# A change to a kernel

A Trainium2 kernel in raw Bass. Each change is traced through the code before it is run; then its result is given, and at the end why.

## The inputs

From the reference program:

~~~python
kernel_name = 'mk_perceiver_d1_seqx_r2_57d936'
~~~

The reference program's inputs, by name, type and shape:

~~~text
x: float32 [1, 512, 1024]
ctx_2048: float32 [1, 8192, 1024]
mask_BxSx4224_bf0: bool [1, 512, 2112]
L0_xattn_wq: float32 [1024, 1024]
L0_xattn_wk: float32 [1024, 1024]
L0_xattn_wv: float32 [1024, 1024]
L0_xattn_wo: float32 [1024, 1024]
L0_attn_Wq: float32 [1024, 1024]
L0_attn_bq: float32 [1024]
L0_attn_Wk: float32 [1024, 1024]
L0_attn_bk: float32 [1024]
L0_attn_Wv: float32 [1024, 1024]
L0_attn_bv: float32 [1024]
L0_ffn_ln_gamma: float32 [1024]
L0_ffn_ln_beta: float32 [1024]
L0_ffn_spline_bases: float32 [64, 16, 16]
L0_ffn_spline_slopes: float32 [64, 16, 16]
L0_ffn_output_scale: float32 [64]
~~~

## The kernel

This version passes the check below. Parts that the changes do not touch are left out, as marked.

~~~python
from contextlib import ExitStack
import concourse.bass as bass
from concourse import mybir
F32 = mybir.dt.float32
F32R = mybir.dt.float32r
ALU = mybir.AluOpType
ACT = mybir.ActivationFunctionType
X = mybir.AxisListType.X
P = 128
T = 512
D = 1024
NT = T // P
NC = D // P
KV = 8192
NB = KV // T
HALF = 512
HEADS = 16
HD = D // HEADS
TOPK = 62
TILES = 64
CLUSTERS = 8
SLICE = D // TILES
# ... lines 23 to 30 left out
WQ, WK, WV = 0, 4, 8
# ... lines 32 to 35 left out
WO = V15 + 2
SV, SQ, SK = WO + 4, WO + 8, WO + 12
T_X = 0
T_P = 8
T_O = T_P + 4 * (NB + 1)
T_Y = T_O + 8
A_Q, A_K, A_V, A_O, A_SV, A_SQ, A_SK = (8 * n for n in range(7))
# ... lines 43 to 48 stand in the diff
    def link(self, ins):
        self.n += 1
        ins.then_inc(self.sem, 1)
        self.eng.wait_ge(self.sem, self.n)
def program(nc, x_in, k_in, v_in, wq, wk, wv, wo, sv, sq, sk, bq, bk, bv, gamma, beta, bases, slopes, scale, out):
    with ExitStack() as ctx:
        def sb(name, shape, dt=F32):
            return ctx.enter_context(nc.sbuf_tensor(name, shape, dt))
        def sem(name):
            return ctx.enter_context(nc.semaphore(name))
        psum = ctx.enter_context(nc.psum_tensor("psum", [P, 8, 512], F32))
        xT = sb("xT", [P, 2, NC, T], F32R)
        qT = sb("qT", [P, 2, NC, T], F32R)
        slot = sb("slot", [P, 4, 2, 2048], F32R)
        klo = sb("klo", [P, NC, T], F32R)
        xres = sb("xres", [P, NT, D])
        oacc = sb("oacc", [P, NT, D])
# ... lines 66 to 72 stand in the diff
        top8 = sb("top8", [HEADS, 8])
        bqc = sb("bqc", [P, NC])
        bkc = sb("bkc", [P, NC])
        steps = sb("steps", [P, GRID])
        stat = sb("stat", [P, NT, 2, 6])
        mv = sb("mv", [P, NT, 2])
        var = sb("var", [P, NT])
        rs0 = sb("rs0", [P, NT])
        rsq = sb("rsq", [P, NT, 3])
# ... lines 82 to 96 left out
        tsc = sb("tsc", [P, TILES])
# ... lines 98 to 101 left out
        slo = sb("slo", [TILES, 3, SLICE])
        pT = xT[:, :, 0:4, :]
        pT_last = xT[:, :, 4:8, :]
        oT = qT
        qa = slot[:, 2:4].rearrange("p s h n -> p (s h n)").rearrange("p (h t) -> p h t", h=HEADS)
        qstack = qT[:].rearrange("p s c t -> p (s c) t")
        kstack = qa
        val = oacc
        qf = prob[:, 0:2]
# ... lines 111 to 117 stand in the diff
        local = slot[0:HEADS, 0, 0, 1536:2048]
        spread = slot[0:TILES, 1, 1, D:2 * D]
        ssign = slot[:, 0, 1, D:2 * D]
        signs = slot[:, 1, 0, 0:D]
        ones = slot[0:TILES, 1, 0, D:D + P]
        onehot = slot[:, 1, 1, 0:NT * TILES].rearrange("p (i t) -> p i t", i=NT)
        gam = raw[:, 0, 0:D]
        bet = raw[:, 0, D:2 * D]
# ... lines 126 to 135 left out
        x_full = [sem(f"x_full{t}") for t in range(NT)]
        raw_full = [sem(f"raw_full{s}") for s in range(2)]
        consts_full = sem("consts_full")
        tables_full = sem("tables_full")
        bv_full = sem("bv_full")
        affine_full = sem("affine_full")
        piece_hi, piece_lo = sem("piece_hi"), sem("piece_lo")
        half_used = sem("half_used")
        ln_var, ln_pow, ln_ready, xn_ready = sem("ln_var"), sem("ln_pow"), sem("ln_ready"), sem("xn_ready")
        t_full, t_hi, t_lo = sem("t_full"), sem("t_hi"), sem("t_lo")
        proj_ready, proj_hi, proj_out = sem("proj_ready"), sem("proj_hi"), sem("proj_out")
        s_ready, row_max, bias_ready = sem("s_ready"), sem("row_max"), sem("bias_ready")
        prev_kept, p_ready, alpha_ready = sem("prev_kept"), sem("p_ready"), sem("alpha_ready")
        alpha_taken, l_scaled, l_done = sem("alpha_taken"), sem("l_scaled"), sem("l_done")
        pv_ready, o_done = sem("pv_ready"), sem("o_done")
        state_zero = sem("state_zero")
        consts_ready = sem("consts_ready")
        pool_step = sem("pool_step")
# ... lines 154 to 159 stand in the diff
        ht_full, ht_out, ho_ready, ho_taken = sem("ht_full"), sem("ht_out"), sem("ho_ready"), sem("ho_taken")
        spread_ready, ssign_full, ssign_ready = sem("spread_ready"), sem("ssign_full"), sem("ssign_ready")
        xln_ready, base_ready = sem("xln_ready"), sem("base_ready")
        xff_ready, gamma_done = sem("xff_ready"), sem("gamma_done")
        xf_ready, sign_ready = sem("xf_ready"), sem("sign_ready")
        mm_ready, mm_full, mm_taken = sem("mm_ready"), sem("mm_full"), sem("mm_taken")
        wide_ready = sem("wide_ready")
        gath_ready, rows_picked, picked = sem("gath_ready"), sem("rows_picked"), sem("picked")
        tile_done, stored = [sem(f"tile_done{i}") for i in range(NT)], sem("stored")
# ... lines 169 to 175 left out
        def vrows(s0, kt, h, dh):
            at = (kt % 2) * D + dh * HALF
            return slot[:, s0 + kt // 2, h, at:at + HALF]
        def consumed(eng, m):
            kind, i = divmod(m, 4)
            if kind in (0, 1, 5, 6):
                eng.wait_ge(proj_ready, 8 * kind + 2 * (i + 1))
            elif i % 2:
                eng.wait_ge(proj_ready, 8 * kind + 2 * (i + 1))
            else:
                eng.wait_ge(half_used, 2 * (kind - 2) + i // 2 + 1)
        @block.sync
        def _(sp):
            def piece(par, src):
                sp.dma_start(raw[:, par, :], src).then_inc(raw_full[par], 16)
            def weight(n, w, i):
                if n >= 2:
                    sp.wait_ge(piece_lo, n - 1)
                piece(n % 2, w[i])
            for t in range(NT):
                sp.dma_start(xres[:, t, :], x_in[t * P:(t + 1) * P, :]).then_inc(x_full[t], 16)
# ... lines 197 to 199 left out
            sp.dma_start(bkc[:], bk).then_inc(consts_full, 16)
# ... lines 201 to 209 left out
            def keys(n_lo, b):
                for i in range(2):
                    sp.wait_ge(piece_lo, n_lo + i)
                    piece(i, k_in[b, i] if isinstance(b, int) else k_in[bass.ds(b, 1), i].rearrange("b p n -> (b p) n"))
            def values(n_lo, b):
                for i in range(2):
                    sp.wait_ge(piece_lo, n_lo + i)
# ... lines 217 to 235 left out
            sp.wait_ge(piece_lo, SK + 4)
            sp.dma_start(gam, gamma.partition_broadcast(P)).then_inc(affine_full, 16)
            sp.dma_start(bet, beta.partition_broadcast(P)).then_inc(affine_full, 16)
            for i in (0, 1, 2, 3):
                sp.wait_ge(tile_done[i], 1)
                sp.dma_start(out[i * P:(i + 1) * P, :], xres[:, i, :]).then_inc(stored, 16)
            sp.wait_ge(stored, 16 * NT)
        @block.gpsimd
        def _(pool):
            chain = Tally(pool, pool_step)
            chain.link(nc.gpsimd.memset(ident[:], 0.0))
            nc.gpsimd.affine_select(out=ident[:], in_=ident[:], compare_op=ALU.not_equal, fill=1.0, base=0,
                                    pattern=[[-1, P]], channel_multiplier=1).then_inc(consts_ready, 1)
            nc.gpsimd.memset(power[:], -0.5).then_inc(consts_ready, 1)
            def rsqrt(k, n):
# ... lines 251 to 277 stand in the diff
            nc.gpsimd.memset(o32[:, 0:320], FAR)
            nc.gpsimd.memset(o32[:, 320:576], 0.0)
            nc.gpsimd.memset(o32[:, 576:896], FAR).then_inc(outside_ready, 1)
            pool.wait_ge(outside_ready, 1)
            def flags(u):
                i, h = divmod(u, HEADS)
# ... lines 284 to 287 left out
                nc.gpsimd.tensor_scalar(flag[0:HEADS, u % FLAGS, :], local[:, i * P:(i + 1) * P].bitcast(F32),
                                        ident[0:HEADS, h:h + 1], 1.0, ALU.mult, ALU.mult).then_inc(flag_ready, 1)
                pool.wait_ge(flag_ready, u + 1)
            def affine(i):
# ... lines 292 to 294 left out
                nc.gpsimd.tensor_tensor(xff, xff, gam, ALU.mult).then_inc(gamma_done, 1)
                pool.wait_ge(gamma_done, i + 1)
                nc.gpsimd.tensor_tensor(xff, xff, bet, ALU.add).then_inc(xf_ready, 1)
                pool.wait_ge(xf_ready, i + 1)
            def base(i):
                pool.wait_ge(xln_ready, i + 1)
                nc.gpsimd.tensor_tensor(xres[:, i, :], xres[:, i, :], xln, ALU.add).then_inc(base_ready, 1)
# ... lines 302 to 320 left out
            for i in range(2):
                pool.wait_ge(wide_ready, i + 1)
                nc.gpsimd.tensor_tensor(xres[:, i, :], xres[:, i, :], wide[i], ALU.add).then_inc(tile_done[i], 1)
                pool.wait_ge(tile_done[i], 1)
        @block.scalar
        def _(act):
            def split(par, full, dst):
                act.wait_ge(raw_full[par], full)
                nc.scalar.copy(dst, raw[:, par, :]).then_inc(piece_hi, 1)
            def weight(n, s, used=None):
                if used is not None:
                    consumed(act, used - 1)
                split(n % 2, 16 * (n // 2 + 1), slot[:, s, 0, :])
            def natural(e, dst, t, hf, bank0=4, ring=2):
                act.wait_ge(t_full, e + 1)
                nc.scalar.copy(dst[:, 0, 4 * hf:4 * hf + 4, t * P:(t + 1) * P],
                               psum[:, bank0 + e % ring, :].rearrange("p (c t) -> p c t", c=4)).then_inc(t_hi, 1)
            def normalise(k, t):
                act.wait_ge(ln_ready, k + 1)
                nc.scalar.activation(oacc[:, t, :], xres[:, t, :], ACT.Identity, bias=rsq[:, t, 0:1],
                                     scale=rsq[:, t, 2:3]).then_inc(xn_ready, 1)
            for t in range(NT + 1):
                if t < NT:
                    normalise(t, t)
# ... lines 345 to 352 stand in the diff
                nc.scalar.copy(dst, psum[:, bank_of(a), :]).then_inc(proj_hi, 1)
            for j in range(4):
                for m in range(2):
                    hi_of(A_Q + 2 * j + m, qT[:, 0, 2 * j + m, :])
                n = WQ + j + 2
# ... lines 358 to 375 left out
            def v_self(eh, t):
                act.wait_ge(proj_ready, A_V + 4 * eh + t + 1)
                nc.scalar.copy(vrows(2, t, 0, eh), psum[:, 4 * (1 - eh) + t, :]).then_inc(proj_hi, 1)
            def turn(e, kt, dst=pT):
                act.wait_ge(t_full, e + 1)
                nc.scalar.copy(dst[:, 0, kt, :], psum[:, 4 + kt % 2, :]).then_inc(t_hi, 1)
# ... lines 382 to 437 left out
            def q_hi(j):
                act.wait_ge(f_ready, j + 1)
                nc.scalar.copy(qstack[0:HD, 2 * j, :], qf[0:HD, j % 2, :])
                nc.scalar.copy(qstack[HD:P, 2 * j + 1, :], qf[HD:P, j % 2, :]).then_inc(fh_ready, 1)
            def k_hi(j):
                act.wait_ge(f_ready, NC + j + 1)
                nc.scalar.copy(kstack[0:HD, 2 * j, :], qf[0:HD, j % 2, :])
                nc.scalar.copy(kstack[HD:P, 2 * j + 1, :], qf[HD:P, j % 2, :]).then_inc(fh_ready, 1)
                nc.scalar.copy(kstack[HD:P, 2 * j, :], qf[0:HD, j % 2, :])
                nc.scalar.copy(kstack[0:HD, 2 * j + 1, :], qf[HD:P, j % 2, :]).then_inc(f_lo, 1)
            for i in range(4):
                weight(SQ + i, (2 + i) % 4, 16 + i + 1)
            for j in range(NC):
# ... lines 451 to 467 stand in the diff
                    act.wait_ge(ho_taken, 2 * (u // HEADS - 1))
                nc.scalar.activation(hprob[u % 3][:], psum[:, u % 3, :], ACT.Exp, bias=hbias[:, u % 4:u % 4 + 1],
                                     scale=S_SCALE, accum_out=hsum[:, (u // HEADS) % 2, u % HEADS:u % HEADS + 1]
                                     ).then_inc(hp_ready, 1)
            def head_turn(u):
# ... lines 473 to 475 left out
                nc.scalar.copy(hpT[:, u % 2, :], psum[:, 3, :]).then_inc(ht_out, 1)
            def sign(i):
                act.wait_ge(xf_ready, i + 1)
                nc.scalar.activation(signs, xff, ACT.Sign).then_inc(sign_ready, 1)
# ... lines 480 to 485 stand in the diff
                    head_exp(u)
                if u == 9:
                    act.wait_ge(ssign_full, 1)
                    nc.scalar.copy(ssign, psum[:, 6:8, :].rearrange("p a t -> p (a t)")).then_inc(ssign_ready, 1)
            sign(NT - 1)
        @block.vector
        def _(dve):
            chain = Tally(dve, dve_step)
            V = nc.vector
            def split_lo(n, par, dst, hi):
                dve.wait_ge(piece_hi, n + 1)
                V.tensor_tensor(dst, raw[:, par, :], hi.bitcast(F32), ALU.subtract).then_inc(piece_lo, 1)
            def weight(n, s):
                split_lo(n, n % 2, slot[:, s, 1, :], slot[:, s, 0, :])
# ... lines 500 to 502 left out
            def variance(n):
                dve.wait_ge(dve_step, chain.n)
                chain.link(V.bn_aggr(mv[:, n, :], stat[:, n].rearrange("p g s -> p (g s)")))
                V.tensor_scalar(var[:, n:n + 1], mv[:, n, 1:2], EPS, None, ALU.add).then_inc(ln_var, 1)
            def stats(src, n):
                for g in range(2):
                    half_stats(src, n, g)
                variance(n)
            def root(k, n):
                dve.wait_ge(ln_pow, k + 1)
                a, b, c = (rsq[:, n, m:m + 1] for m in range(3))
                chain.link(V.scalar_tensor_tensor(out=a, in0=rs0[:, n:n + 1], scalar=var[:, n:n + 1],
# ... lines 515 to 528 stand in the diff
                at = (4 * hf, 4 * hf + 4)
                V.tensor_tensor(dst[:, 1, at[0]:at[1], t * P:(t + 1) * P],
                                psum[:, bank0 + e % ring, :].rearrange("p (c t) -> p c t", c=4),
                                dst[:, 0, at[0]:at[1], t * P:(t + 1) * P].bitcast(F32),
                                ALU.subtract).then_inc(t_lo, 1)
            V.memset(nbias[:], BIG)
            V.memset(lsum[:], 0.0)
            for g in range(GRID):
# ... lines 537 to 554 stand in the diff
                V.tensor_tensor(dst, psum[:, bank_of(a), :], hi.bitcast(F32), ALU.subtract).then_inc(proj_out, 1)
            for j in range(4):
                for m in range(2):
                    lo_of(A_Q + 2 * j + m, qT[:, 1, 2 * j + m, :], qT[:, 0, 2 * j + m, :])
                weight(WQ + j + 2, j % 2)
            dve.wait_ge(t_full, T_X + 8)
# ... lines 561 to 565 left out
            def row_bias(u, q, j, first=False):
                dve.wait_ge(s_ready, u + 1)
                V.tensor_reduce(rmax[:, q:q + 1], psum[:, q, :], X, ALU.max).then_inc(row_max, 1)
# ... lines 569 to 575 left out
            def row_sums(j):
                dve.wait_ge(alpha_ready, 4 * (j + 1))
                V.tensor_tensor(lsum[:], lsum[:], alpha[:], ALU.mult).then_inc(l_scaled, 1)
                dve.wait_ge(l_scaled, j + 1)
                V.tensor_tensor(lsum[:], lsum[:], rsum[:], ALU.add).then_inc(l_done, 1)
            def v_self(eh, t):
                dve.wait_ge(proj_hi, A_V + 4 * eh + t + 1)
                V.tensor_tensor(vrows(2, t, 1, eh), psum[:, 4 * (1 - eh) + t, :], vrows(2, t, 0, eh).bitcast(F32),
                                ALU.subtract).then_inc(proj_out, 1)
            def out_add(j, g):
                dh, q = divmod(g, NT)
                dve.wait_ge(pv_ready, 8 * j + g + 1)
                o = oacc[:, q, dh * HALF:(dh + 1) * HALF]
                V.scalar_tensor_tensor(out=o, in0=o, scalar=alpha_o[:, q:q + 1], in1=psum[:, 6 + g % 2, :],
                                       op0=ALU.mult, op1=ALU.add).then_inc(o_done, 1)
            def turn_lo(e, kt, dst=pT):
                dve.wait_ge(t_hi, e + 1)
                V.tensor_tensor(dst[:, 1, kt, :], psum[:, 4 + kt % 2, :], dst[:, 0, kt, :].bitcast(F32),
                                ALU.subtract).then_inc(t_lo, 1)
# ... lines 595 to 673 left out
            def residual(eh, t):
                dve.wait_ge(proj_ready, A_O + 4 * eh + t + 1)
                r = xres[:, t, eh * HALF:(eh + 1) * HALF]
                V.scalar_tensor_tensor(out=r, in0=psum[:, 4 * eh + t, :], scalar=linv[:, t:t + 1], in1=r,
                                       op0=ALU.mult, op1=ALU.add).then_inc(proj_out, 1)
            for t in range(NT):
                residual(0, t)
            dve.wait_ge(proj_out, A_O + NT)
            for t in range(NT):
                half_stats(xres[:, t, :], t, 0)
            for i in range(2):
                weight(SV + i, (2 + i) % 4)
            dve.wait_ge(t_full, T_Y)
            for t in range(NT + 2):
                if t < NT:
                    residual(1, t)
# ... lines 690 to 697 stand in the diff
            for i in range(2, 4):
                weight(SV + i, (2 + i) % 4)
            dve.wait_ge(tables_full, 48)
            chain.link(V.tensor_reduce(slo[:, 0, :], tables[:, 1, :].rearrange("p (j g) -> p j g", j=SLICE), X,
                                       ALU.add))
            V.tensor_scalar(slo[:, 1, :], slo[:, 0, :], 0.0, None, ALU.is_gt)
            chain.link(V.tensor_scalar(slo[:, 2, :], slo[:, 0, :], 0.0, None, ALU.is_lt))
            chain.link(V.tensor_tensor(slo[:, 1, :], slo[:, 1, :], slo[:, 2, :], ALU.subtract))
            dve.wait_ge(bv_full, 16)
            def values(eh, t):
                dve.wait_ge(proj_ready, A_SV + 4 * eh + t + 1)
                V.tensor_tensor(val[:, t, eh * HALF:(eh + 1) * HALF], psum[:, 4 * (1 - eh) + t, :],
                                bvb[:, eh * HALF:(eh + 1) * HALF], ALU.add).then_inc(proj_out, 1)
# ... lines 711 to 716 left out
            dve.wait_ge(proj_out, A_SQ)
            weight(SQ + 3, 1)
            def biased(j, a, bias):
                dve.wait_ge(proj_ready, a + 1)
                if j >= 2:
                    dve.wait_ge(f_lo_of[j - 2][0], f_lo_of[j - 2][1])
                    if j - 2 < NC:
                        dve.wait_ge(sq_ready, j - 1)
                V.tensor_scalar(qf[:, j % 2, :], psum[:, 6 + j % 2, :], bias, None,
                                ALU.add).then_inc(f_ready, 1)
                dve.wait_ge(f_ready, j + 1)
            f_lo_of = [(fh_ready, j + 1) for j in range(NC)] + [(f_lo, j + 1) for j in range(NC)]
            def q_lo(j):
                biased(j, A_SQ + j, bqc[:, j:j + 1])
                dve.wait_ge(fh_ready, j + 1)
                V.tensor_tensor(qstack[HD:P, 2 * j, :], qf[0:HD, j % 2, :], qstack[0:HD, 2 * j, :].bitcast(F32),
# ... lines 733 to 740 stand in the diff
                V.tensor_tensor(klo[HD:P, j, :], qf[HD:P, j % 2, :], kstack[HD:P, 2 * j + 1, :].bitcast(F32),
                                ALU.subtract).then_inc(proj_out, 1)
            dve.wait_ge(consts_full, 32)
            for j in range(NC):
                q_lo(j)
                if j in (5, 7):
                    weight(SK + (j - 5) // 2, (j - 5) // 2)
            def top_round(r):
                chain.link(V.max(out=top8[:], in_=norms))
# ... lines 750 to 774 stand in the diff
                if u >= 4:
                    dve.wait_ge(hp_ready, u - 3)
                V.tensor_scalar(hbias[:, u % 4:u % 4 + 1], hmax[:, u % 2:u % 2 + 1], -S_SCALE, None,
                                ALU.mult).then_inc(hbias_ready, 1)
            def heads_out(i, hf):
                dve.wait_ge(ho_ready, HEADS * i + 8 * hf + 8)
                chain.link(V.reciprocal(hinv[:], hsum[:, i % 2, 8 * hf:8 * hf + 8]))
# ... lines 782 to 788 left out
                V.tensor_tensor(r, r, tmp, ALU.add).then_inc(ho_taken, 1)
                dve.wait_ge(ho_taken, 2 * i + hf + 1)
            def route(i, step):
# ... lines 792 to 801 left out
                elif step == 2:
                    normalise(xres[:, i, :], xln, k, n, xln_ready)
                elif step == 3:
                    dve.wait_ge(xln_ready, i + 1)
                    stats(xln, n + 1)
                elif step == 4:
# ... lines 808 to 814 stand in the diff
                                           op1=ALU.add).then_inc(xf_ready, 1)
                elif step == 6:
                    dve.wait_ge(sign_ready, i + 1)
                    if i == 0:
                        dve.wait_ge(ssign_ready, 1)
                    chain.link(V.tensor_tensor(signs, signs.bitcast(F32), ssign.bitcast(F32), ALU.mult))
# ... lines 821 to 845 left out
                elif step == 12:
# ... lines 847 to 853 left out
                    V.scalar_tensor_tensor(out=mmx[:, 1, :], in0=oh32, scalar=small[:, 3:4], in1=tsc[:],
                                           op0=ALU.mult, op1=ALU.subtract).then_inc(mm_ready, 1)
            def extremes(i):
                dve.wait_ge(mm_full, i + 1)
                bank = psum[0:TILES, turn_bank(i), :]
                V.tensor_reduce(tmm[:, 0, i:i + 1], bank[:, P:2 * P], X, ALU.min)
                V.tensor_reduce(tmm[:, 1, i:i + 1], bank[:, 2 * P:3 * P], X, ALU.max)
                V.tensor_copy(ohT[:, i, :], bank[:, 0:P]).then_inc(mm_taken, 1)
            beside = {4: (1,), 5: (2,), 6: (3,), 7: (4,), 13: (6,), 14: (7,), 15: (8,)}
# ... lines 863 to 869 stand in the diff
                    dve.wait_ge(ho_taken, 2 * i + 1)
                    route(i, 0)
                if i >= 1:
                    if h == 3:
                        heads_out(i - 1, 1)
                    for step in beside.get(h, ()):
# ... lines 876 to 928 left out
            for i in range(NT):
                t3 = [P, TILES, SLICE]
                V.tensor_tensor(wide[i].rearrange("p (t j) -> p t j", t=TILES),
                                onehot[:, i, :].bitcast(F32).unsqueeze(2).to_broadcast(t3),
                                u[:, i, :].unsqueeze(1).to_broadcast(t3), ALU.mult).then_inc(wide_ready, 1)
                if i >= 2:
                    dve.wait_ge(wide_ready, i + 1)
                    V.tensor_tensor(xres[:, i, :], xres[:, i, :], wide[i], ALU.add).then_inc(tile_done[i], 1)
        @block.tensor
        def _(pe):
            def mm3(dst, st, mov, first, last):
                for n, (a, c) in enumerate(((0, 0), (0, 1), (1, 0))):
                    ins = nc.tensor.matmul(dst, st(a), mov(c), start=first and n == 0, stop=last and n == 2)
                return ins
            def natural(e, src, t, hf, bank0=4, ring=2):
                if ring == 2:
                    pe.wait_ge(t_lo, e - 1)
                for c in range(4):
                    at = (4 * hf + c) * P
                    ins = nc.tensor.transpose(psum[:, bank0 + e % ring, c * P:(c + 1) * P], src[:, t, at:at + P],
                                              ident[:])
                ins.then_inc(t_full, 1)
            pe.wait_ge(consts_ready, 1)
            for t in range(NT):
# ... lines 953 to 965 stand in the diff
                    if side:
                        side(a)
            def rows(n, s, dh, bank0, src, ready):
                pe.wait_ge(piece_lo, n + 1)
                w = wrows(s)
# ... lines 971 to 976 stand in the diff
                        ins.then_inc(proj_ready, 1)
                if dh == 0:
                    ins.then_inc(half_used, 1)
            pe.wait_ge(t_lo, 8)
            for j in range(4):
                columns(WQ + j, j % 2, A_Q + 2 * j, lambda a: pe.wait_ge(proj_out, a - 1) if a >= 2 else None)
            for j in range(4):
                columns(WK + j, j % 2, A_K + 2 * j, lambda a: pe.wait_ge(proj_out, a - 1))
            def scores(u, q, s0):
                for c in range(NC):
                    ins = mm3(psum[:, q, :], lambda h: qT[:, h, c, q * P:(q + 1) * P], lambda h: kchunk(s0, c, h),
                              c == 0, c == NC - 1)
                ins.then_inc(s_ready, 1)
            def own_values(t, eh, dh):
                if eh == 0 and dh == 0 and t == 2:
                    pe.wait_ge(proj_out, A_V)
# ... lines 993 to 996 left out
            def turn(e, kt):
                pe.wait_ge(t_lo, e - 1)
                for q in range(NT):
                    ins = nc.tensor.transpose(psum[:, 4 + kt % 2, q * P:(q + 1) * P],
                                              prob[:, q, kt * P:(kt + 1) * P], ident[:])
                ins.then_inc(t_full, 1)
            rows(WV, 0, 0, 4, xT, lambda t: own_values(t, 0, 0))
            pe.wait_ge(proj_out, A_V)
# ... lines 1005 to 1008 left out
            pe.wait_ge(proj_out, A_V + 4)
            rows(WV + 3, 1, 1, 0, xT, lambda t: own_values(t, 1, 1))
            turn(T_P + 3, 3)
            def with_values(j, g, s0, free, src=pT):
                dh, q = divmod(g, NT)
                if free is not None:
                    pe.wait_ge(o_done, free)
                for kt in range(4):
                    ins = mm3(psum[:, 6 + g % 2, :], lambda h: src[:, h, kt, q * P:(q + 1) * P],
                              lambda h: vrows(s0, kt, h, dh), kt == 0, kt == 3)
                ins.then_inc(pv_ready, 1)
# ... lines 1020 to 1022 left out
            for q in range(NT):
                pe.wait_ge(piece_lo, K0 + 2)
                pe.wait_ge(proj_out, A_V + 4 + q + 1)
# ... lines 1026 to 1028 left out
            def block_scores(b, keys_lo):
                pe.wait_ge(piece_lo, keys_lo)
# ... lines 1031 to 1039 left out
            with pe.Fori(1, NB - 1) as b:
                block_scores(b, LOOP0 + 4 * (b - 1))
                pe.wait_ge(piece_lo, LOOP0 + 4 * (b - 1) + 2)
# ... lines 1043 to 1045 left out
            pe.wait_ge(piece_lo, V14 + 2)
# ... lines 1047 to 1053 left out
            pe.wait_ge(piece_lo, V15 + 2)
# ... lines 1055 to 1059 left out
            def wo_ready(t, eh, dh):
                if eh == 0 and dh == 0:
                    if t == 0:
                        pe.wait_ge(t_lo, T_O + 4)
                    if t >= 1:
                        q = t - 1
                        pe.wait_ge(o_done, 8 * NB + 4 + q + 1)
                        natural(T_O + 4 + q, oacc, q, 1)
                if eh == 0 and dh == 1 and t == 0:
                    pe.wait_ge(o_done, 8 * NB + 8)
                    natural(T_O + 7, oacc, 3, 1)
                if eh == 0 and dh == 1:
                    pe.wait_ge(t_lo, T_O + 5 + t)
# ... lines 1073 to 1080 stand in the diff
                    pe.wait_ge(proj_out, A_O + 4)
                for hf in range(2):
                    natural(T_Y + 2 * t + hf, oacc, t, hf, 0)
            for eh in range(2):
                for dh in range(2):
                    i = 2 * eh + dh
                    rows(WO + i, (2 + i) % 4, dh, 4 * eh, oT, lambda t: wo_ready(t, eh, dh))
            def sv_ready(t, eh, dh):
                if eh == 0 and dh == 0:
# ... lines 1090 to 1092 left out
                    pe.wait_ge(proj_out, A_O + 4 + t + 1)
            for eh in range(2):
                for dh in range(2):
                    i = 2 * eh + dh
                    rows(SV + i, (2 + i) % 4, dh, 4 * (1 - eh), xT, lambda t: sv_ready(t, eh, dh))
            def norm(j):
# ... lines 1099 to 1121 stand in the diff
                at = slice(i * P, (i + 1) * P)
                if i == 0:
                    pe.wait_ge(f_lo, h // 2 + 1)
                    pe.wait_ge(proj_out, A_SK + h // 2 + 1)
                if u >= 3:
                    pe.wait_ge(hp_ready, u - 2)
                dst = psum[:, u % 3, :]
                nc.tensor.matmul(dst, qstack[:, h, at], kstack[:, h, :], start=True, stop=False)
                nc.tensor.matmul(dst, qstack[half, h, at], klo[half, h // 2, :], start=False, stop=False)
                pe.wait_ge(flag_ready, u + 1)
                if u == 0:
                    pe.wait_ge(outside_ready, 1)
# ... lines 1134 to 1139 stand in the diff
                    pe.wait_ge(ht_out, u)
                for kt in range(4):
                    ins = nc.tensor.transpose(psum[:, 3, kt * P:(kt + 1) * P], hprob[u % 3][:, kt * P:(kt + 1) * P],
                                              ident[:])
                ins.then_inc(ht_full, 1)
            def head_values(u):
                i, h = divmod(u, HEADS)
# ... lines 1147 to 1153 left out
                for kt in range(4):
                    ins = nc.tensor.matmul(psum[:, 4 + 2 * (i % 2) + h // 8, (h % 8) * HD:(h % 8 + 1) * HD],
                                           hpT[:, u % 2, kt * P:(kt + 1) * P], val[:, kt, h * HD:(h + 1) * HD],
                                           start=(kt == 0), stop=(kt == 3))
                ins.then_inc(ho_ready, 1)
            def mm_turn(i):
                pe.wait_ge(mm_ready, i + 1)
                pe.wait_ge(ho_taken, 2 * (i + 2) if i + 1 < NT else 2 * i)
                if i >= 2:
                    pe.wait_ge(mm_taken, i - 1)
                bank = psum[0:TILES, turn_bank(i), :]
                nc.tensor.transpose(bank[:, 0:P], onehot[:, i, :].bitcast(F32), ident[:])
# ... lines 1166 to 1172 stand in the diff
                if u == 6:
                    pe.wait_ge(spread_ready, 1)
                    for s in range(2):
                        ins = nc.tensor.matmul(psum[:, 6 + s, :], ones, spread[:, s * HALF:(s + 1) * HALF],
                                               start=True, stop=True)
                    ins.then_inc(ssign_full, 1)
                if 2 <= u <= NU + 1:
# ... lines 1180 to 1182 left out
            pe.wait_ge(hp_ready, NU)
# ... lines 1184 to 1196 left out
            pe.wait_ge(ht_out, NU)
# ... lines 1198 to 1202 left out
def kernel(**inputs):
# ... lines 1204 to 1208 left out
    def columns(w):
        return np.ascontiguousarray(w.reshape(8, 128, 4, 256).transpose(2, 1, 0, 3)).reshape(4, 128, 2048)
# ... lines 1211 to 1236 left out
~~~

## The check

Each version is built for the chip and then run in the instruction-level simulator with its race detector on. The run must end, and the outputs must be finite and agree with the reference within bounds. A version can fail by a data race, a semaphore race, a deadlock, NaN or inf, wrong values, a read of memory that it has not written, or a refusal by the build. The simulator fills memory that was never written with NaN and refuses most reads of bytes that still belong to an earlier tile.

## Change 1, to the kernel above

~~~diff
--- before.py
+++ after.py
@@ -43,6 +43,7 @@
 NU = NT * HEADS
 FLAGS = 8
 AHEAD = 4
+FIRST = 3
 class Tally:
     def __init__(self, eng, sem):
         self.eng, self.sem, self.n = eng, sem, 0
@@ -66,7 +67,7 @@
         raw = sb("raw", [P, 2, 2048])
         prob = sb("prob", [P, 4, T])
         ident = sb("ident", [P, P])
-        heads = sb("heads", [P, NC, HEADS])
+        halves = sb("halves", [P, 2])
         tables = sb("tables", [TILES, 2, SLICE * GRID])
         gath = sb("gath", [TILES, 4])
         spare = sb("spare", [P, T])
@@ -111,7 +112,7 @@
         sqr = prob[:, 2:4]
         bvb = prob[:].rearrange("p a t -> p (a t)")[:, 0:D]
         norms = spare[0:HEADS, :]
-        hprob = [prob[:, 0], prob[:, 1], spare]
+        hprob = [spare, prob[:, 0], prob[:, 1]]
         hpT = prob[:, 2:4]
         outside = slot[:, 0, 0, 0:896]
         flag = slot[:, 0, 1, 0:FLAGS * P].rearrange("p (r q) -> p r q", r=FLAGS)
@@ -154,6 +155,7 @@
         dve_step = sem("dve_step")
         f_ready, fh_ready, f_lo = sem("f_ready"), sem("fh_ready"), sem("f_lo")
         sq_ready, norm_part = sem("sq_ready"), sem("norm_part")
+        norms_kept, norms_turned = sem("norms_kept"), sem("norms_turned")
         local_ready, outside_ready = sem("local_ready"), sem("outside_ready")
         flag_ready = sem("flag_ready")
         hs_ready, hbias_ready, hp_ready = sem("hs_ready"), sem("hbias_ready"), sem("hp_ready")
@@ -251,27 +253,38 @@
                 pool.wait_ge(ln_var, k + 1)
                 nc.gpsimd.tensor_tensor(rs0[:, n:n + 1], var[:, n:n + 1], power[:], ALU.pow).then_inc(ln_pow, 1)
                 pool.wait_ge(ln_pow, k + 1)
+            def shift(k, n):
+                rsqrt(k, n)
+                a, b, c = (rsq[:, n, m:m + 1] for m in range(3))
+                if k >= NT:
+                    pool.wait_ge(xn_ready, NT)
+                chain.link(nc.gpsimd.tensor_scalar(a, rs0[:, n:n + 1], var[:, n:n + 1], rs0[:, n:n + 1], ALU.mult,
+                                                   ALU.mult))
+                chain.link(nc.gpsimd.tensor_scalar(b, a, -0.5, 1.5, ALU.mult, ALU.add))
+                chain.link(nc.gpsimd.tensor_tensor(c, b, rs0[:, n:n + 1], ALU.mult))
+                nc.gpsimd.tensor_scalar(a, mv[:, n, 0:1], c, -1.0, ALU.mult, ALU.mult).then_inc(ln_ready, 1)
+                pool.wait_ge(ln_ready, k + 1)
             pool.wait_ge(consts_ready, 2)
             for t in range(NT):
-                rsqrt(t, t)
-            pool.wait_ge(piece_hi, 1)
-            nc.gpsimd.tensor_tensor(slot[:, 0, 1, :], raw[:, 0, :], slot[:, 0, 0, :].bitcast(F32),
-                                    ALU.subtract).then_inc(piece_lo, 1)
-            pool.wait_ge(piece_lo, 1)
-            chain.link(nc.gpsimd.memset(heads[:], 0.0))
-            for j in range(NC):
-                nc.gpsimd.memset(heads[0:HD, j, 2 * j:2 * j + 1], 1.0)
-                ins = nc.gpsimd.memset(heads[HD:P, j, 2 * j + 1:2 * j + 2], 1.0)
-            ins.then_inc(consts_ready, 1)
+                shift(t, t)
+            chain.link(nc.gpsimd.memset(halves[:], 0.0))
+            nc.gpsimd.memset(halves[0:HD, 0:1], 1.0)
+            nc.gpsimd.memset(halves[HD:P, 1:2], 1.0).then_inc(consts_ready, 1)
             pool.wait_ge(consts_ready, 3)
             for t in range(NT):
-                rsqrt(NT + t, t)
+                shift(NT + t, t)
             for j in range(NC):
                 pool.wait_ge(f_ready, j + 1)
                 if j >= 2:
                     pool.wait_ge(norm_part, j - 1)
                 nc.gpsimd.tensor_tensor(sqr[:, j % 2], qf[:, j % 2], qf[:, j % 2], ALU.mult).then_inc(sq_ready, 1)
                 pool.wait_ge(sq_ready, j + 1)
+            for i in range(2, 4):
+                pool.wait_ge(piece_hi, SK + i + 1)
+                pool.wait_ge(piece_lo, SK + i)
+                nc.gpsimd.tensor_tensor(slot[:, i % 2, 1, :], raw[:, i % 2, :], slot[:, i % 2, 0, :].bitcast(F32),
+                                        ALU.subtract).then_inc(piece_lo, 1)
+                pool.wait_ge(piece_lo, SK + i + 1)
             consumed(pool, 26)
             o32 = outside.bitcast(F32)
             chain.link(nc.gpsimd.memset(flag[:].bitcast(F32), 0.0))
@@ -345,8 +358,7 @@
                 if t >= 1:
                     for hf in range(2):
                         natural(T_X + 2 * (t - 1) + hf, xT, t - 1, hf, 0, NC)
-                if t == 2:
-                    weight(WQ, 0)
+            act.wait_ge(piece_lo, 1)
             weight(WQ + 1, 1)
             def hi_of(a, dst):
                 act.wait_ge(proj_ready, a + 1)
@@ -451,17 +463,17 @@
                 q_hi(j)
                 if j in (5, 7):
                     weight(SK + (j - 5) // 2, (j - 5) // 2, 23 + (j - 5) // 2)
-            for j in range(NC):
+            for j in range(NC - 1):
                 k_hi(j)
                 if j in (1, 3):
                     weight(SK + 2 + j // 2, j // 2, 25 + j // 2)
             def head_exp(u):
                 act.wait_ge(hbias_ready, u + 1)
-                if u < 2:
-                    act.wait_ge(f_lo, NC - 1 + u)
-                    act.wait_ge(proj_out, A_SK + NC - 1 + u)
-                if u == 2:
+                if u == 0:
                     act.wait_ge(local_ready, 1)
+                if u in (1, 2):
+                    act.wait_ge(f_lo, NC - 2 + u)
+                    act.wait_ge(proj_out, A_SK + NC - 2 + u)
                 if u >= 3:
                     act.wait_ge(ht_full, u - 2)
                 if u % HEADS == 0 and u >= 2 * HEADS:
@@ -480,6 +492,8 @@
             for u in range(NU + 2):
                 if u >= HEADS and u < NU and u % HEADS == 12:
                     sign(u // HEADS - 1)
+                if u == 2:
+                    k_hi(NC - 1)
                 if u >= 2:
                     head_turn(u - 2)
                 if u < NU:
@@ -515,14 +529,9 @@
                                                   in1=rs0[:, n:n + 1], op0=ALU.mult, op1=ALU.mult))
                 chain.link(V.tensor_scalar(b, a, -0.5, 1.5, ALU.mult, ALU.add))
                 chain.link(V.tensor_tensor(c, b, rs0[:, n:n + 1], ALU.mult))
-                return a, c
-            def shift(k, n):
-                if k >= NT:
-                    dve.wait_ge(xn_ready, NT)
-                a, c = root(k, n)
-                V.tensor_scalar(a, mv[:, n, 0:1], c, -1.0, ALU.mult, ALU.mult).then_inc(ln_ready, 1)
+                return c
             def normalise(src, dst, k, n, done):
-                _, c = root(k, n)
+                c = root(k, n)
                 V.tensor_scalar(dst, src, mv[:, n, 0:1], c, ALU.subtract, ALU.mult).then_inc(done, 1)
             def natural(e, dst, t, hf, bank0=4, ring=2):
                 dve.wait_ge(t_hi, e + 1)
@@ -537,18 +546,15 @@
                 V.memset(steps[:, g:g + 1], float(g))
             V.memset(oacc[:, :, :].rearrange("p a b -> p (a b)")[:, 0:1], 0.0).then_inc(state_zero, 1)
             dve.wait_ge(state_zero, 1)
-            for t in range(NT + 1):
-                if t < NT:
-                    dve.wait_ge(x_full[t], 16)
-                    stats(xres[:, t, :], t)
-                if t >= 1:
-                    shift(t - 1, t - 1)
-                if t >= 2:
-                    for hf in range(2):
-                        natural(T_X + 2 * (t - 2) + hf, xT, t - 2, hf, 0, NC)
-            for hf in range(2):
-                natural(T_X + 6 + hf, xT, 3, hf, 0, NC)
-            dve.wait_ge(piece_lo, 1)
+            for t in range(NT):
+                dve.wait_ge(x_full[t], 16)
+                stats(xres[:, t, :], t)
+            dve.wait_ge(raw_full[0], 16)
+            V.tensor_copy(slot[:, 0, 0, :], raw[:, 0, :]).then_inc(piece_hi, 1)
+            weight(WQ, 0)
+            for t in range(NT):
+                for hf in range(2):
+                    natural(T_X + 2 * t + hf, xT, t, hf, 0, NC)
             weight(WQ + 1, 1)
             def lo_of(a, dst, hi):
                 dve.wait_ge(proj_hi, a + 1)
@@ -690,8 +696,6 @@
                     dve.wait_ge(proj_out, A_O + 4 + t + 1)
                     half_stats(xres[:, t, :], t, 1)
                     variance(t)
-                if 1 <= t <= NT:
-                    shift(NT + t - 1, t - 1)
                 if t >= 2:
                     for hf in range(2):
                         natural(T_Y + 2 * (t - 2) + hf, xT, t - 2, hf, 0)
@@ -733,8 +737,9 @@
                                 ALU.subtract)
                 V.tensor_tensor(qstack[0:HD, 2 * j + 1, :], qf[HD:P, j % 2, :],
                                 qstack[HD:P, 2 * j + 1, :].bitcast(F32), ALU.subtract).then_inc(proj_out, 1)
+            def k_bias(j):
+                biased(NC + j, A_SK + j, bkc[:, j:j + 1])
             def k_lo(j):
-                biased(NC + j, A_SK + j, bkc[:, j:j + 1])
                 dve.wait_ge(fh_ready, NC + j + 1)
                 V.tensor_tensor(klo[0:HD, j, :], qf[0:HD, j % 2, :], kstack[0:HD, 2 * j, :].bitcast(F32),
                                 ALU.subtract)
@@ -750,25 +755,32 @@
                 if (r + 1) * 8 > TOPK:
                     chain.link(V.memset(top8[:, TOPK - 8 * r:8], -1.0))
                 chain.link(V.match_replace(out=norms, in_to_replace=top8[:], in_values=norms, imm_value=-1.0))
-            for j in range(NC):
-                k_lo(j)
+            rounds = {2: ((1,), (2,)), 3: ((3,), (4,)), 4: ((5,), (6,)), 5: ((7,), ())}
+            for j in range(NC - 1):
+                k_bias(j)
                 if j == 0:
                     dve.wait_ge(norm_part, NC)
-                    chain.link(V.tensor_copy(norms, psum[0:HEADS, 2, :]))
-                if j in (1, 3):
-                    weight(SK + 2 + j // 2, j // 2)
-                for r in {0: (0, 1), 1: (2,), 2: (3, 4), 3: (5,), 4: (6, 7)}.get(j, ()):
+                    V.tensor_copy(tsc[:], psum[:, 2, 0:NT * HEADS]).then_inc(norms_kept, 1)
+                for r in rounds.get(j, ((), ()))[0]:
                     top_round(r)
-                if j == 6:
+                if j == 5:
                     V.memset(norms[:, 0:1], -1.0)
                     chain.link(V.memset(norms[:, T - 1:T], -1.0))
                     consumed(dve, 26)
                     V.tensor_scalar(local, norms, -1.0, None, ALU.not_equal).then_inc(local_ready, 1)
-            consumed(dve, 27)
-            V.tensor_tensor(spread.rearrange("p (t j) -> p t j", t=TILES),
-                            ident[0:TILES, 0:TILES].unsqueeze(2).to_broadcast([TILES, TILES, SLICE]),
-                            slo[:, 1, :].unsqueeze(1).to_broadcast([TILES, TILES, SLICE]), ALU.mult)
-            V.tensor_scalar(ones, ident[0:TILES, :], 0.0, 1.0, ALU.mult, ALU.add).then_inc(spread_ready, 1)
+                k_lo(j)
+                if j == 1:
+                    dve.wait_ge(norms_turned, 1)
+                    chain.link(V.tensor_copy(norms, psum[0:HEADS, 3, :]))
+                    top_round(0)
+                for r in rounds.get(j, ((), ()))[1]:
+                    top_round(r)
+            def slope_signs():
+                consumed(dve, 27)
+                V.tensor_tensor(spread.rearrange("p (t j) -> p t j", t=TILES),
+                                ident[0:TILES, 0:TILES].unsqueeze(2).to_broadcast([TILES, TILES, SLICE]),
+                                slo[:, 1, :].unsqueeze(1).to_broadcast([TILES, TILES, SLICE]), ALU.mult)
+                V.tensor_scalar(ones, ident[0:TILES, :], 0.0, 1.0, ALU.mult, ALU.add).then_inc(spread_ready, 1)
             def head_bias(u):
                 dve.wait_ge(hs_ready, u + 1)
                 chain.link(V.tensor_reduce(hmax[:, u % 2:u % 2 + 1], psum[:, u % 3, :], X, ALU.max))
@@ -808,7 +820,7 @@
                     normalise(xln, xff, k + 1, n + 1, xff_ready)
                 elif step == 5:
                     dve.wait_ge(affine_full, 32)
-                    _, c = root(k + 1, n + 1)
+                    c = root(k + 1, n + 1)
                     chain.link(V.scalar_tensor_tensor(out=xff, in0=xln, scalar=mv[:, n + 1, 0:1], in1=gam,
                                                       op0=ALU.subtract, op1=ALU.mult))
                     V.scalar_tensor_tensor(out=xff, in0=xff, scalar=c, in1=bet, op0=ALU.mult,
@@ -863,7 +875,12 @@
             beside_later = {0: (9,), 1: (10,), 2: (11,), 3: (12,)}
             for u in range(NU):
                 i, h = divmod(u, HEADS)
+                if u == 2:
+                    k_bias(NC - 1)
+                    k_lo(NC - 1)
                 head_bias(u)
+                if u == 3:
+                    slope_signs()
                 if h == 11:
                     heads_out(i, 0)
                 if h == 12:
@@ -953,13 +970,15 @@
                 pe.wait_ge(xn_ready, t + 1)
                 for hf in range(2):
                     natural(T_X + 2 * t + hf, oacc, t, hf, 0, NC)
-            def columns(n, s, a0, free, side=None):
+            def columns(n, s, a0, free, side=None, amid=None):
                 pe.wait_ge(piece_lo, n + 1)
                 w = wcols(s)
                 for m in range(2):
                     a = a0 + m
                     free(a)
                     for c in range(NC):
+                        if amid and c == NC // 2:
+                            amid(a)
                         ins = mm3(psum[:, bank_of(a), :], lambda h: w[:, h, c, m * P:(m + 1) * P],
                                   lambda h: xT[:, h, c, :], c == 0, c == NC - 1)
                     ins.then_inc(proj_ready, 1)
@@ -971,6 +990,8 @@
                 for t in range(NT):
                     ready(t)
                     for c in range(4):
+                        if n == WO + 3 and t == NT - 1 and c == 3:
+                            y_turn(0)
                         ins = mm3(psum[:, bank0 + t, :], lambda h: src[:, h, 4 * dh + c, t * P:(t + 1) * P],
                                   lambda h: w[:, h, c, :], dh == 0 and c == 0, dh == 1 and c == 3)
                     if dh == 1:
@@ -1073,8 +1094,6 @@
                 if eh == 1 and dh == 0 and t == 0:
                     pe.wait_ge(t_lo, T_Y)
                     pe.wait_ge(o_done, 8 * (NB + 1))
-                if eh == 1 and dh == 1 and t == 3:
-                    y_turn(0)
             def y_turn(t):
                 pe.wait_ge(xn_ready, NT + t + 1)
                 if t == 0:
@@ -1099,23 +1118,28 @@
                 pe.wait_ge(sq_ready, j + 1)
                 if j == 0:
                     pe.wait_ge(consts_ready, 3)
-                    pe.wait_ge(proj_out, A_SV + 7)
-                nc.tensor.matmul(psum[0:HEADS, 2, :], heads[:, j, :], sqr[:, j % 2, :], start=(j == 0),
-                                 stop=(j == NC - 1)).then_inc(norm_part, 1)
+                    pe.wait_ge(proj_out, A_SV + 8)
+                for t in range(NT):
+                    at = t * HEADS + 2 * j
+                    ins = nc.tensor.matmul(psum[:, 2, at:at + 2], sqr[:, j % 2, t * P:(t + 1) * P], halves[:],
+                                           start=True, stop=True)
+                ins.then_inc(norm_part, 1)
             def beside(a):
                 if a - A_SQ >= 1 and a < A_SK:
                     norm(a - A_SQ - 1)
                 if a == A_SK:
                     norm(NC - 1)
+                if a == A_SK + 1:
+                    pe.wait_ge(norms_kept, 1)
+                    for t in range(NT):
+                        ins = nc.tensor.transpose(psum[0:HEADS, 3, t * P:(t + 1) * P],
+                                                  tsc[:, t * HEADS:(t + 1) * HEADS], ident[:])
+                    ins.then_inc(norms_turned, 1)
             def head_bank_free(a):
                 if a < A_SQ + 2:
                     pe.wait_ge(proj_out, A_SV + 4)
                 else:
                     pe.wait_ge(f_ready, a - A_SQ - 1)
-            for j in range(4):
-                columns(SQ + j, (2 + j) % 4, A_SQ + 2 * j, head_bank_free, beside)
-            for j in range(4):
-                columns(SK + j, j % 2, A_SK + 2 * j, head_bank_free, beside)
             def head_scores(u):
                 i, h = divmod(u, HEADS)
                 half = slice(0, HD) if h % 2 == 0 else slice(HD, P)
@@ -1134,6 +1158,14 @@
                 first = (NT - 1 - i) * P
                 nc.tensor.matmul(dst, flag[:, u % FLAGS, :], outside[:, first:first + T], start=False,
                                  stop=True).then_inc(hs_ready, 1)
+            def first_scores(a):
+                if a == A_SK + NC - 1:
+                    for u in range(FIRST):
+                        head_scores(u)
+            for j in range(4):
+                columns(SQ + j, (2 + j) % 4, A_SQ + 2 * j, head_bank_free, beside)
+            for j in range(4):
+                columns(SK + j, j % 2, A_SK + 2 * j, head_bank_free, beside, first_scores)
             def head_turn(u):
                 pe.wait_ge(hp_ready, u + 1)
                 if u >= 1:
@@ -1166,7 +1198,7 @@
                 nc.tensor.transpose(bank[:, P:2 * P], mmx[:, 0, :], ident[:])
                 nc.tensor.transpose(bank[:, 2 * P:3 * P], mmx[:, 1, :], ident[:]).then_inc(mm_full, 1)
             for u in range(NU + 3):
-                if u < NU:
+                if FIRST <= u < NU:
                     if u % HEADS == 6 and u >= 2 * HEADS:
                         mm_turn(u // HEADS - 2)
                     head_scores(u)
~~~

### Trace

1. Hunks in order.
- `FIRST = 3` is added.
- `heads` becomes `halves [P, 2]`.
- `hprob` rotates to `[spare, prob0, prob1]`.
- Semaphores `norms_kept` and `norms_turned` are added.
- Pool: `shift` moves here (rsq, mv, var, rs0). The WQ low half goes, and low halves of SK+2 and SK+3 arrive (slots 0 and 1, raw 0 and 1).
- Act: WQ high half goes. `k_hi(7)` moves to u == 2, and the `head_exp` waits change.
- DVE: `shift` goes and WQ high and low arrive. `k_lo` splits into `k_bias` and `k_lo`, norms go through `tsc` and bank 3, rounds are rescheduled, and `slope_signs` moves to u == 3.
- PE: `y_turn(0)` moves inside `rows`. The norm matmuls are transposed (bank 2), four transposes go to bank 3, and scores 0..2 are issued inside column A_SK+7.

2. Pool `shift`. Operands are fp32 `[P,1]` SBUF views, with no PSUM. `a = rs0*var*rs0`, `b = 1.5-0.5a`, `c = b*rs0`, then `a = -mean*c`, as the DVE did. Each intermediate passes `chain.link`, which waits on `pool_step`, so each later read has its producer's completion. Two pointer scalars share fp32, as the DVE form would also need. Does k = 4 overwrite `rsq` while Act reads it? `pool.wait_ge(xn_ready, NT)` closes that.

3. Can the DVE overwrite `mv[:, t]` for the second norm before Pool has read it? Pool's last read increments `ln_ready`, Act's `normalise` waits for it and raises `xn_ready`, PE transposes after that, and DVE `natural` waits on `t_hi`. Second-norm `variance` is far behind that chain. Ordered.

4. WQ. `dve.wait_ge(raw_full[0], 16)`, the copy raises `piece_hi` to 1, and `split_lo(0)` waits for 1 and raises `piece_lo` to 1. Act waits `piece_lo >= 1` before `weight(WQ + 1, 1)` makes `piece_hi` 2. One writer at a time, so no increment can stand in for another. Piece 2 reloads raw 0 only after `piece_lo` 1. The copy's output dtype is F32R, and the low half subtracts what was actually stored, so the pair stays consistent if the copy converts as Act's did; the Trainium skill does not say how F32R rounds. The first transposes use eight banks (`NC` ring) and PE waits for no `t_lo` there, so the later DVE naturals do not block those transposes.

5. `halves`: the zero memset is linked; two one-memsets follow and only the second increments. Is the first covered? The Trainium skill's GPSIMD page says completion needs all eight cores, and each core takes its instructions in order, so the second's completion covers the first. `pe.wait_ge(consts_ready, 3)` precedes use.

6. `y_turn(0)` now sits in `rows(WO+3)`, t = 3, c = 3, with bank 7's group open. It writes banks 0 and 1, so bank 7's bits survive. It waits for `xn_ready` 5, which needs `residual(1,0)`, hence `proj_ready` A_O+5, raised by t = 0 of the same call. Then `variance(0)`, Pool `shift(4,0)` and Act follow. No part waits for t = 3. The name is defined before that call runs.

7. Norms. For j and t, stationary `sqr[:, j%2, t*P:...]` and moving `halves` give a [128,2] result at columns 16t+2j. j=0,t=0: 0..1; j=4,t=2: 40..41; j=7,t=3: 62..63. Every matmul is alone with start=True, so clearing bank bits loses no sum, and data remain. Bank 2 (and later 3) was last read by `values(1, t)` through A_SV+8, which the altered wait names. `norm_part` still rises once per j, so Pool's `norm_part >= j-1` still protects `sqr`.

8. DVE copies 64 columns to `tsc` after `norm_part` 8. PE's `beside(A_SK+1)` waits `norms_kept` and transposes [128,16] blocks into `psum[0:16, 3, t*P...]`, head row 2j+half, column t*128+q: the old layout of `norms`. Cycle? PE at A_SK+1 needs the DVE past `k_bias(0)`, which, of the K columns, needs only A_SK+0's `proj_ready`. DVE waits `norms_turned` after `k_lo(1)`, whose column was signalled before the side call. Later overwrites of `tsc` follow `norms_turned`. Whether `tsc` holds a constant from start is in left-out lines; its route writers are not printed.

9. Rounds: 0 after j=1; 1,2 at j=2; 3,4 at j=3; 5,6 at j=4; 7 at j=5 before `local`. Eight in order, the last still trimmed for TOPK. `consumed(dve, 26)` is `proj_ready >= 54`, columns through A_SK+5, before `local` overwrites slot 0.

10. SK+2 and SK+3 low halves on Pool. Piece parity: blocks load raw 0 then 1 in pairs, so SK is even and `raw[:, i % 2]` matches. Act's SK+2 high half follows `consumed(24)`, `proj_ready >= 50`, so slot 0's old low half is also free. `piece_lo` waits SK+2 then SK+3 keep a single incrementer. SP's gamma load waits SK+4, after both raw reads. Could Pool be stuck earlier? Its squares need `f_ready` 8 and `norm_part` 6, both from the SQ phase.

11. Scores 0..2 inside A_SK+7, at c = 4. Bank 7 has an open group; scores use 0, 1, 2. Bank 2's reader finished by `norms_kept`. Waits: `f_lo >= 2`, `proj_out >= A_SK+2`, `flag_ready >= 3`, and at u = 0 `outside_ready >= 1`, which Pool raises before its flags. Flags need `local` (after `k_bias(5)`) and Pool past `consumed(pool, 26)` = 54. `head_bank_free(A_SK+7)` needs `f_ready` 14, also `k_bias(5)`. None needs `proj_ready` 56. Pool's piece SK+3 needs Act after `k_hi(3)`, before PE starts that column. The lines placing the first flags are left out; flags 0..2 have no earlier ring user with FLAGS = 8.

12. Tail. DVE: `head_bias(0)`, `head_bias(1)`, then `k_bias(7)` waits 56, which PE reaches after the three scores. Act: `head_exp(0)`, `head_exp(1)`, then `k_hi(7)` waits `f_ready` 16, then `head_turn(0)`. PE's `head_turn(0)` needs only `hp_ready` 1. `head_exp(1)` needs `f_lo` 7 and `proj_out` A_SK+7, from `k_hi(6)` and `k_lo(6)`, both in the seven-trip loops. No cycle.

13. Buffers of `hprob`. u=0 writes `spare`, aliasing `norms`: `local_ready` follows the last norms read. u=1 writes prob0 = `qf[0]`, last read for k 6: waits 7 and A_SK+7. u=2 writes prob1 = `qf[1]`, last read for k 7: waits 8 and A_SK+8. PE's bank 3 write in `head_turn(0)` follows `hp_ready` 1, hence `local_ready`, hence the DVE norms copy. `hpT` overlays `sqr`; its PE readers precede `ht_full`.

14. `slope_signs` after `head_bias(3)`: `consumed(dve, 27)` is 56, already met. PE asks `spread_ready` at u = 6, after scores 3..6, so DVE is not held. Banks 6 and 7 are then free because `k_bias(7)` precedes it. PE's loop skips u < 3 for scores, so `hs_ready` is 64 in total.

15. Space shrinks: 512 bytes per partition of `heads` become 8. No certain fault was found. The riskiest new access is the write of `hprob[2]` over `qf[1]` while `k_hi(7)` and `k_lo(7)` move late; `act.wait_ge(proj_out, A_SK + NC - 2 + u)` with u = 2, beside the `f_lo` wait, closes it. Remaining doubt sits in left-out uses of `tsc` and in the F32R copy on DVE. The forecast is a pass.

Verdict before the run: it passes the check (chance of passing: 83 in 100).

### Result

The version passed the check.

## Why change 1 passed

A near version failed with a semaphore race:

~~~text
SemaphoreRace: Activation (I-611) increments semaphore 110:piece_hi from 1 to 2 and is not ordered after DVE (I-1458)'s wait for it >= 1, which can be met by DVE (I-1456) (incremented it to 1) and also by this update: on hardware the wait may pass after either.
~~~

From that version to this one:

~~~diff
--- before.py
+++ after.py
@@ -359,4 +359,5 @@
                     for hf in range(2):
                         natural(T_X + 2 * (t - 1) + hf, xT, t - 1, hf, 0, NC)
+            act.wait_ge(piece_lo, 1)
             weight(WQ + 1, 1)
             def hi_of(a, dst):
~~~

The easiest place to break is the first weight piece. DVE now raises `piece_hi` from 0 to 1 with `V.tensor_copy(slot[:, 0, 0, :], raw[:, 0, :])`. It then waits for 1 inside `weight(WQ, 0)`, whose subtraction reads that copy. Act's `weight(WQ + 1, 1)` increments the same semaphore.

The near version lacked `act.wait_ge(piece_lo, 1)`. Its message says Act (I-611) takes `piece_hi` from 1 to 2 without being ordered after DVE's wait (I-1458), which either that update or DVE's own increment (I-1456) can meet. If Act counted first, DVE could subtract before its copy had landed.

The added wait closes this. `piece_lo` reaches 1 only when DVE's subtraction completes, after the wait on `piece_hi`; only then can Act count. The rule behind the message: an increment, other than the intended one, that could meet a wait must be ordered after it or after the increments that it counted. Before the change, Act made both early `piece_hi` increments, so Pool's wait for 1 could be met only by Act's first copy.

The other moved work holds as well. The late `k_hi(NC - 1)` is guarded by the `f_lo` and `proj_out` waits before `hprob[2]` overwrites `qf[1]`. The nested scores use banks 0 to 2, apart from the open projection group.

On a chip. No chip run of this version is shown, and a pass in the simulator leaves that open.

The trace in hindsight. The forecast was right. Step 4 decided it: it traced `piece_hi` to 1, `piece_lo` to 1, then Act's increment to 2, and quoted the wait that the near version lacked. Step 15 ranked the `hprob[2]` overwrite as riskiest, while the near run broke at step 4's place. The pass settles, for the simulator, the doubts about `tsc` and the DVE copy to F32R. Steps 8, 10 and 11 leaned on left-out lines: the other users of `tsc`, the parity of `SK`, and the placing of the first flags.

To carry over. When the first increment of a counting semaphore moves to another engine, check that the old engine's next increment is ordered after every wait it could meet, or after the increments that the wait counted, here after the wait through `piece_lo`.
